# A change to a kernel

A Trainium2 kernel in Tile. Each change is traced through the code before it is run; then its result is given, and at the end why.

## The inputs

The reference program's inputs, by name, type and shape:

~~~text
L0_attn_x: float32 [8, 1024, 512]
L0_attn_W1: float32 [512, 3072]
L0_attn_b1: float32 [3072]
L0_attn_W2: float32 [1024, 512]
L0_attn_b2: float32 [512]
L0_attn_init_h: float32 [1024]
L0_ffn_gate_w: float32 [512, 32]
L0_ffn_shared_gate_w: float32 [512, 1024]
L0_ffn_shared_up_w: float32 [512, 1024]
L0_ffn_shared_down_w: float32 [1024, 512]
L0_ffn_routed_gate_w: float32 [32, 512, 1024]
L0_ffn_routed_up_w: float32 [32, 512, 1024]
L0_ffn_routed_down_w: float32 [32, 1024, 512]
~~~

## The kernel

This version passes the check below. Parts that the changes do not touch are left out, as marked.

~~~python
from contextlib import ExitStack
import concourse.bass as bass
import concourse.tile as tile
from concourse import mybir
from concourse.masks import make_identity
from concourse._compat import with_exitstack
FP = mybir.dt.float32
I32 = mybir.dt.int32
AF = mybir.ActivationFunctionType
ALU = mybir.AluOpType
AX = mybir.AxisListType
ET = mybir.EngineType
DRAM = bass.MemoryType.DRAM
PSUM = bass.MemoryType.PSUM
P = 128
T = 512
NT = T // P
C = 384
CT = C // P
# ... lines 20 to 23 left out
EPS = 1e-5
# ... lines 25 to 42 left out
):
    nc = tc.nc
    B, S, H = x.shape
    N = B * S
    DI = init_h.shape[0]
    E, _, I = rgate_w.shape
    KH = H // P
    NJ = DI // P
    NI = I // P
    NTILE = N // P
    NCHUNK = N // T
    CPS = S // T
    assert len(WIDTHS) == E and max(WIDTHS) <= C and list(WIDTHS) == sorted(WIDTHS, reverse=True)
    KOV = -(-(N - WIDTHS[-1]) // C)
    least = [sum(w + 1 for w in WIDTHS[E - m :]) for m in range(1, E + 1)]
    MAXOV = max(m + 1 + (N - n) // C for m, n in enumerate(least) if n <= N)
    NCOL = (E + MAXOV) * CT
    xf = x.rearrange("b s h -> (b s) h")
    of = out.rearrange("b s h -> (b s) h")
    const = ctx.enter_context(tc.tile_pool(name="const", bufs=1))
    dram = ctx.enter_context(tc.tile_pool(name="dram", bufs=1, space=DRAM))
    rec1 = dram.tile([N + 1, H], FP, name="rec1")
    rec2 = dram.tile([N + 1, 3 * H], FP, name="rec2")
    def work(name):
        return pools["work"].tile([P, 512], FP, tag="w", name=name)
    pools = {}
    ident = const.tile([P, P], FP, name="ident")
    make_identity(nc, ident)
    ones = const.tile([P, P], FP, name="ones")
# ... lines 72 to 75 left out
        base=0, channel_multiplier=-1,
    )
    later = []
    def iota(name, n, step, base, cm=0):
        tf = const.tile([P, n], FP, name=name)
        def fill():
            ti = const.tile([P, n], I32, name=name + "_i", tag="iota_i")
            nc.gpsimd.iota(ti, pattern=[[step, n]], base=base, channel_multiplier=cm)
            nc.vector.tensor_copy(tf, ti)
        later.append(fill)
        return tf
    NIO = max(NCOL, P)
    desc = iota("desc", E, -1, E)
    iot = iota("iot", NIO, 1, 0)
    thr = iota("thr", KOV, C, 0)
    wid = const.tile([P, E], FP, name="wid")
# ... lines 92 to 98 stand in the diff
    b2b = const.tile([P, H], FP, name="b2b")
    carry = const.tile([P, NJ], FP, name="carry")
    rank = const.tile([P, NTILE], FP, name="rank")
    emax = const.tile([P, NTILE], FP, name="emax")
    idx = const.tile([P, NCOL], I32, name="idx")
# ... lines 104 to 120 left out
        def weight(self, tag):
            q = "gud".index(tag)
            w = self.alloc_w([P, KH * I], f"{self.name}_w{tag}")
            w = w.rearrange("p (k f) -> p k f", k=(KH, KH, NI)[q])
            self.src = self.src or self.w_src()
            nc.sync.dma_start(out=w, in_=self.src[q].rearrange("(k p) f -> p k f", p=P))
            self.wt.append(w)
# ... lines 128 to 140 left out
        def gather_in(self):
            self.xs = self._gather(rec1, H, "xs")
        def gather_rest(self):
            self.rest = self._gather(rec2, 3 * H, "rest")
        def transpose(self, t):
            if t >= len(self.tiles):
                return
            n = self.tiles[t][1]
            if t == 0:
                self.xsT = self.alloc([P, KH, C], "xsT", f"{self.name}_xsT")
            ps = work(f"{self.name}_tp{t}")
            for k in range(KH):
                nc.tensor.transpose(
                    ps[:, k * P : k * P + n], self.xs[t][:n, k * P : (k + 1) * P], ident[:n, :n]
                )
            nc.vector.tensor_copy(
                self.xsT[:, :, t * P : t * P + n],
                ps.rearrange("p (k q) -> p k q", k=KH)[:, :, :n],
            )
# ... lines 160 to 220 left out
    def alloc2(shape, tag, name):
        bufs = {"xs": 2 * CT, "xsT": 2, "sig": 2, "h": 3, "z": 3, "s": 2, "yT": 2, "rest": CT + 1}
        pool = pools["in" if tag in ("xs", "xsT") else "by"]
        return pool.tile(shape, FP, tag=tag, name=name, bufs=bufs[tag])
    chunks = [
        Chunk(
            alloc2, alloc_w, f"e{e}", [idx[:, e * CT + t : e * CT + t + 1] for t in range(CT)],
            WIDTHS[e], lambda e=e: expert(eid[0:1, e : e + 1]),
# ... lines 229 to 237 stand in the diff
    KQ = KH // 2
    cols = {
        "f": (W1, DI), "i": (W1, 2 * DI), "h": (W1, 0), "g": (sgate_w, 0), "u": (sup_w, 0),
# ... lines 241 to 247 stand in the diff
    one = c1.enter_context(tc.tile_pool(name="one", bufs=1))
    ps_u = c1.enter_context(tc.tile_pool(name="ps_u", bufs=1, space=PSUM))
    pools["work"] = c1.enter_context(tc.tile_pool(name="ps_p", bufs=1, space=PSUM))
# ... lines 251 to 253 left out
    jp = cj.enter_context(tc.tile_pool(name="jp", bufs=2, side="right"))
    ps_b = cj.enter_context(tc.tile_pool(name="ps_b", bufs=3, space=PSUM, side="right"))
    ps_x = cj.enter_context(tc.tile_pool(name="ps_x", bufs=1, space=PSUM, side="right"))
    now = 0
    steps = {}
    def at(slot, what, *args):
        assert slot >= now
        steps.setdefault(slot, []).append(lambda: what(*args))
    xnTs = {}
    class Prep:
# ... lines 264 to 266 left out
        def load(self, t):
            i = self.c * NT + t
            x_t = xp.tile([P, H], FP, tag="x", name=f"x{i}")
            nc.sync.dma_start(out=x_t, in_=xf[i * P : (i + 1) * P, :])
            self.xs[t] = x_t
        def stats(self, t):
# ... lines 273 to 289 stand in the diff
                ALU.subtract, ALU.mult,
            )
# ... lines 292 to 298 stand in the diff
                )
            nc.scalar.copy(
                xnTs[self.c][:, :, t * P : (t + 1) * P],
                tp.rearrange("p (k q) -> p k q", k=KH),
            )
        def router(self):
# ... lines 305 to 335 left out
        def scale(self, t):
            i = self.c * NT + t
            xn = self.xs.pop(t)
            nc.vector.tensor_scalar(xn, xn, self.sc[:, t : t + 1], None, ALU.mult)
# ... lines 340 to 355 stand in the diff
    vrow = const.tile([4 * NJ, P], FP, name="vrow")
    nc.sync.dma_start(out=vrow[0 : 3 * NJ, :], in_=b1.rearrange("(c p) -> c p", p=P))
# ... lines 358 to 366 stand in the diff
        )
    for n in range(3):
        load(n)
# ... lines 370 to 386 stand in the diff
    sums = {}
    def sum_tile(n):
        sums[n] = jp.tile([P, 4, KQ, P], FP, tag="sums", name=f"sums{n}", bufs=3)
    def combine(n, q):
        if q == 0:
            sum_tile(n)
        s = sums[n]
        A11, A12, A21, A22 = blocks(n)
# ... lines 395 to 403 stand in the diff
        nc.sync.dma_start(
            out=sdram[n % JC][:, :], in_=sums[n].rearrange("p s k f -> p (s k f)")
        )
    def fetch(n):
        sum_tile(n)
        nc.sync.dma_start(
            out=sums[n].rearrange("p s k f -> p (s k f)"), in_=sdram[n % JC][:, :]
        )
# ... lines 412 to 424 stand in the diff
        B11, B12, B21, B22 = (
            b[:, k : k + KQ, m : m + HT] for k in (0, KQ) for m in (0, HT)
        )
        o = jp.tile([P, KQ, HT], FP, tag=f"t{q}", name=f"t{q}_{c}", bufs=1)
        l, r = {
            1: lambda: (B12, B11), 2: lambda: (B22, tsum[c, 1]),
            3: lambda: (B22, B12), 4: lambda: (B21, tsum[c, 2]),
        }[q]()
        nc.vector.tensor_tensor(o, l, r, ALU.subtract)
        tsum[c, q] = o
    for c in range(1, NCHUNK):
# ... lines 436 to 444 stand in the diff
        def B(k, m):
            return b[:, k * KQ : (k + 1) * KQ, m * HT : (m + 1) * HT]
        lhs, rhs, bank = {
# ... lines 448 to 462 left out
        ps = banks[n, bank][:, :HT]
# ... lines 464 to 469 left out
        def part(tag, bufs):
            o = jp.tile([P, HT], FP, tag=tag, name=f"{tag}{n}", bufs=bufs)
            outs[n, tag] = o
            return o
        def evict(o, block):
# ... lines 475 to 485 stand in the diff
        def join(eng, out, *tags):
            l, r = (outs.pop((n, tag)) for tag in tags)
            at(now + 1, lambda: eng.tensor_tensor(out, l, r, ALU.add))
        if name == "P2":
# ... lines 490 to 503 stand in the diff
            natural.pop(n)
    ORDER = (("P1", 0), ("P4", 2), ("P5", 0), ("P7", 1), ("P2", 0), ("P6", 0), ("P3", 0))
    rnn_h, ffn_h = {}, {}
    class Cell:
        def __init__(self, c, p):
            self.c, self.p = c, p
# ... lines 510 to 516 stand in the diff
        def less(self, v):
            v = getattr(self, v)
            nc.gpsimd.tensor_tensor(v, self.m, v, ALU.subtract)
        def exp(self, v):
# ... lines 521 to 525 left out
        def total(self):
            self.d = self.tmp("d")
            nc.vector.tensor_tensor(self.d, self.i, self.f, ALU.add)
        def invert(self, s):
            nc.vector.reciprocal(self.d[:, s, :], self.d[:, s, :])
        def divide(self, v):
# ... lines 532 to 538 stand in the diff
        def value(self):
            nc.vector.scalar_tensor_tensor(self.h, self.e, 0.5, self.h, ALU.min, ALU.add)
        def weighed(self):
            nc.vector.tensor_tensor(self.f, self.f, self.h, ALU.mult)
        def scan(self, s):
# ... lines 544 to 550 stand in the diff
                h[:, s, :], self.i[:, s, :], self.f[:, s, :], start[:, j : j + 1],
                ALU.mult, ALU.add,
# ... lines 553 to 593 stand in the diff
    def out_block(half, k, m):
        w = (W2, sdown_w)[half].rearrange("(q k p) f -> p q k f", k=2, p=P)
# ... lines 596 to 610 stand in the diff
            1: lambda: (B12, B11), 3: lambda: (B22, B12),
# ... lines 612 to 627 stand in the diff
        u, name = next(out_next, (None, None))
        if u is None:
            return
        half = u[1]
        o = out_w[u, name] = out_tile(f"w{name}_{half}")
        if name in ("P1", "P2", "P3"):
            k, m = {"P1": (0, 0), "P2": (1, 0), "P3": (1, 1)}[name]
            nc.sync.dma_start(out=o, in_=out_block(half, k, m))
        else:
            q = {"P5": 1, "P6": 2, "P7": 3, "P4": 4}[name]
            nc.sync.dma_start(out=o.rearrange("p q f -> p (q f)"), in_=tdram[half, q][:, :])
    HALF = 2 * P
    def out_part(c, half, p):
        h = (rnn_h, ffn_h)[half][c, p]
        return [h[:, k, m * HALF : (m + 1) * HALF] for m in range(2) for k in range(2)]
    def out_combine(c, half, q, p):
        if p == 0:
            out_s[q] = op.tile([P, NP, HALF], FP, tag=f"s{q}", name=f"s{q}_{c}_{half}")
        A11, A12, A21, A22 = out_part(c, half, p)
        o = out_s[q][:, p, :]
        eng, l, r, op_ = {
# ... lines 649 to 651 left out
            4: lambda: (nc.vector, A12, out_s[2][:, p, :], ALU.subtract),
        }[q]()
        eng.tensor_tensor(o, l, r, op_)
# ... lines 655 to 714 stand in the diff
            return xp.tile(shape, FP, tag="x", name=name)
        def bc(self, ap, n):
            return ap.unsqueeze(2).to_broadcast([P, ap.shape[1], n])
        def rep(self, ap, n):
            return ap.unsqueeze(1).to_broadcast([P, n, ap.shape[1]])
        run = None
        oos = []
        def ranks(self, q):
            G = self.G
            q *= G
            oh = self.big([P, G, E], f"ohd{q}")
            nc.vector.tensor_tensor(
# ... lines 727 to 732 stand in the diff
                nc.vector.tensor_copy(prev[:, 0, :], self.run)
            for i in range(1, G):
# ... lines 735 to 742 stand in the diff
            )
# ... lines 744 to 807 stand in the diff
            far = one.tile([P, NTILE], FP, name="fars")
# ... lines 809 to 860 stand in the diff
    first.normal(NT - 1)
    first.transpose(NT - 1)
    vps = work("vps")
    nc.tensor.transpose(vps[:, : 4 * NJ], vrow, ident[: 4 * NJ, : 4 * NJ])
    vec = const.tile([P, 4 * NJ], FP, name="vec")
# ... lines 866 to 872 left out
    nc.vector.tensor_scalar(ginit, ge, 1.0, None, ALU.add)
# ... lines 874 to 928 stand in the diff
        while filled < due(now):
            next(fill)
# ... lines 931 to 933 left out
    pools["wa"] = c2.enter_context(
        tc.tile_pool(name="wa", bufs=1, side="right", reuse_waits="tile")
    )
    pools["in"] = c2.enter_context(
        tc.tile_pool(name="in2", bufs=2, side="right", reuse_waits="tile")
    )
    ps_w = ctx.enter_context(
# ... lines 941 to 962 stand in the diff
        tc.tile_pool(name="ps_acc", bufs=4, space=PSUM, reuse_waits="tile")
    )
    with ExitStack() as c3:
        pools["wb"] = c3.enter_context(tc.tile_pool(name="wb", bufs=1, reuse_waits="tile"))
        pools["by"] = c3.enter_context(tc.tile_pool(name="by", bufs=2, reuse_waits="tile"))
# ... lines 968 to 984 left out
    with tc.tile_pool(name="wo", bufs=3) as wo, tc.tile_pool(name="so", bufs=3) as so:
# ... lines 986 to 1012 left out
def kernel(**inputs):
# ... lines 1014 to 1020 left out
    for name in _INS:
        a = _np.ascontiguousarray(inputs[name])
        arrays[f"in_{name}_dram"] = a
        args.append(nc.dram_tensor(f"in_{name}_dram", a.shape, _mybir.dt.from_np(a.dtype), kind="ExternalInput").ap())
    for i, (shape, dtype) in enumerate(_OUTS):
        dt = _mybir.dt.from_np(_np.dtype(dtype))
        args.append(nc.dram_tensor(f"out_{i}_dram", shape, dt, kind="ExternalOutput").ap())
# ... lines 1028 to 1032 left out
~~~

## The check

Each version is built for the chip and then run in the instruction-level simulator with its race detector on. The run must end, and the outputs must be finite and agree with the reference within bounds. A version can fail by a data race, a semaphore race, a deadlock, NaN or inf, wrong values, a read of memory that it has not written, or a refusal by the build. The simulator fills memory that was never written with NaN and refuses most reads of bytes that still belong to an earlier tile. Tile gives a tile its slot at its first write; tiles of one tag take their slots in the order in which the code first writes them, while other ready work may be reordered; a deadlock over slots is found when the kernel is built.

## Change 1, to the kernel above

~~~diff
--- before.py
+++ after.py
@@ -92,7 +92,7 @@
     def widths(first, last):
         for e in range(first, last):
             nc.vector.memset(wid[:, e : e + 1], float(WIDTHS[e]))
-    tokm = iota("tokm", NTILE, P, -N, cm=1)
+    tok = iota("tok", NTILE, P, 0, cm=1)
     mhalf = const.tile([P, NT], FP, name="mhalf")
     nc.vector.memset(mhalf, -0.5)
     gw = const.tile([P, KH, E], FP, name="gw")
@@ -229,9 +229,13 @@
         )
         for e in range(E)
     ]
-    KINDS = "fihgu"
     NP = DI // (2 * P)
-    JC = NP * len(KINDS)
+    JOBS = [
+        (int(pair), kind)
+        for word in "0fih 1fih 0gu 2fih 1gu 3fih 2gu 3gu".split()
+        for pair, kinds in [(word[0], word[1:])] for kind in kinds
+    ]
+    JC = len(JOBS)
     SC = 7 * JC
     NJOB = NCHUNK * JC
     HT = T // 2
@@ -241,7 +245,7 @@
     }
     sdram = [dram.tile([P, 4 * KQ * P], FP, name=f"sdram{q}") for q in range(JC)]
     c1 = ExitStack()
-    hp = c1.enter_context(tc.tile_pool(name="hp", bufs=10))
+    hp = c1.enter_context(tc.tile_pool(name="hp", bufs=1))
     xp = c1.enter_context(tc.tile_pool(name="xp", bufs=5))
     op = c1.enter_context(tc.tile_pool(name="op", bufs=1))
     sm = c1.enter_context(tc.tile_pool(name="sm", bufs=2))
@@ -273,17 +277,20 @@
             i = self.c * NT + t
             if t == 0:
                 self.mv = sm.tile([P, NT, 2], FP, tag="mv", name=f"mv{self.c}")
+                self.rs = sm.tile([P, NT], FP, tag="rs", name=f"rs{self.c}")
             st = sm.tile([P, 6], FP, tag="st", name=f"st{i}")
             nc.vector.bn_stats(st, self.xs[t])
             nc.vector.bn_aggr(self.mv[:, t, :], st)
-            nc.sync.dma_start(out=rec2[i * P : (i + 1) * P, :H], in_=self.xs[t])
-            if t == 0:
-                self.rs = sm.tile([P, NT], FP, tag="rs", name=f"rs{self.c}")
-            n = 1 if self.c == 0 else NT
-            if (t + 1) % n == 0:
-                rs = self.rs[:, t + 1 - n : t + 1]
-                nc.vector.tensor_scalar(rs, self.mv[:, t + 1 - n : t + 1, 1], EPS, None, ALU.add)
-                nc.gpsimd.tensor_tensor(rs, rs, mhalf[:, :n], ALU.pow)
+        def variance(self, t, n):
+            nc.vector.tensor_scalar(
+                self.rs[:, t : t + n], self.mv[:, t : t + n, 1], EPS, None, ALU.add
+            )
+        def spread(self, t, n):
+            rs = self.rs[:, t : t + n]
+            nc.gpsimd.tensor_tensor(rs, rs, mhalf[:, :n], ALU.pow)
+        def keep(self):
+            rows = slice(self.c * T, (self.c + 1) * T)
+            nc.sync.dma_start(out=rec2[rows, :H], in_=xf[rows, :])
         def normal(self, t):
             nc.vector.tensor_scalar(
                 self.xs[t], self.xs[t], self.mv[:, t, 0:1], self.rs[:, t : t + 1],
@@ -292,7 +299,10 @@
         def transpose(self, t):
             if t == 0:
                 xnTs[self.c] = jp.tile([P, KH, T], FP, tag="xnT", name=f"xnT{self.c}")
-            tp = work(f"tp{self.c * NT + t}")
+            if self.c or t > 1:
+                tp = work(f"tp{self.c * NT + t}")
+            else:
+                tp = ps_x.tile([P, 512], FP, tag=f"x{t}", name=f"tp{t}")
             for k in range(KH):
                 nc.tensor.transpose(
                     tp[:, k * P : (k + 1) * P], self.xs[t][:, k * P : (k + 1) * P], ident
@@ -340,16 +350,18 @@
             at(now + 2, lambda: nc.sync.dma_start(out=rec1[i * P : (i + 1) * P, :], in_=xn))
         def plan(self, g):
             for t in range(NT):
-                late = 16 if g == 0 else 0
-                at(g + 2 + 2 * t + late, self.load, t)
-                at(g + (12, 14, 16, 18)[t] + late, self.stats, t)
-                at(g + (50, 52, 54, 56)[t], self.normal, t)
-                at(g + (52, 54, 56, 58)[t], self.transpose, t)
-                at(g + (120, 122, 124, 126)[t], self.scale, t)
-            at(g + 66, self.router)
-            at(g + 78, self.logits)
-            at(g + 81, self.choose)
-            at(g + 107, self.score)
+                at(g + 50 + 2 * t, self.load, t)
+                at(g + 70 + 2 * t, self.stats, t)
+                at(g + 106 + 2 * t, self.normal, t)
+                at(g + 108 + 2 * t, self.transpose, t)
+                at(g + 133 + t, self.scale, t)
+            at(g + 60, self.keep)
+            at(g + 78, self.variance, 0, NT)
+            at(g + 82, self.spread, 0, NT)
+            at(g + 118, self.router)
+            at(g + 126, self.logits)
+            at(g + 128, self.choose)
+            at(g + 132, self.score)
     first = Prep(0)
     for t in range(NT):
         first.load(t)
@@ -358,9 +370,9 @@
     nc.sync.dma_start(out=vrow[3 * NJ :, :], in_=init_h.rearrange("(c p) -> c p", p=P))
     natural = {}
     def load(n):
-        q = n % JC
-        src, base = cols[KINDS[q % 5]]
-        base += q // 5 * 2 * P
+        p, kind = JOBS[n % JC]
+        src, base = cols[kind]
+        base += p * 2 * P
         w = natural[n] = jp.tile([P, KH, 2 * P], FP, tag="nat", name=f"nat{n}", bufs=4)
         nc.sync.dma_start(
             out=w, in_=src[:, base : base + 2 * P].rearrange("(k p) f -> p k f", p=P)
@@ -370,17 +382,17 @@
     nc.sync.dma_start(out=gw, in_=gate_w.rearrange("(k p) e -> p k e", p=P))
     def zero_rows():
         nc.sync.dma_start(out=b2b, in_=b2.unsqueeze(0).to_broadcast([P, H]))
-        zrow = op.tile([1, H], FP, tag="o", name="zrow", bufs=4)
+        zrow = op.tile([1, H], FP, tag="ea", name="zrow")
         nc.vector.memset(zrow, 0.0)
         nc.gpsimd.dma_start(out=rec1[N : N + 1, :], in_=zrow)
         for q in range(3):
             nc.gpsimd.dma_start(out=rec2[N : N + 1, q * H : (q + 1) * H], in_=zrow)
-    at(60, zero_rows)
+    at(30, zero_rows)
     at(4, later[0])
     for k, fill in enumerate(later[1:]):
-        at(16 + 4 * k, fill)
+        at(36 + 4 * k, fill)
     for k in range(4):
-        at(50 + 3 * k, widths, k * E // 4, (k + 1) * E // 4)
+        at(60 + 3 * k, widths, k * E // 4, (k + 1) * E // 4)
     def blocks(n):
         w = natural[n]
         return [w[:, k : k + KQ, m : m + P] for m in (0, P) for k in (0, KQ)]
@@ -395,9 +407,9 @@
         if q == 0:
             nc.gpsimd.tensor_tensor(s[:, 0], A21, A22, ALU.add)
         elif q == 1:
-            nc.vector.tensor_tensor(s[:, 1], s[:, 0], A11, ALU.subtract)
+            nc.gpsimd.tensor_tensor(s[:, 1], s[:, 0], A11, ALU.subtract)
         elif q == 3:
-            nc.vector.tensor_tensor(s[:, 3], A12, s[:, 1], ALU.subtract)
+            nc.gpsimd.tensor_tensor(s[:, 3], A12, s[:, 1], ALU.subtract)
         else:
             nc.gpsimd.tensor_tensor(s[:, 2], A11, A21, ALU.subtract)
     def save(n):
@@ -412,13 +424,12 @@
     for n in range(NJOB):
         if n >= 3:
             at(7 * (n - 2) + 2, load, n)
-        if n >= 2 * JC:
+        if n >= JC:
             at(7 * (n - 2) + 4, fetch, n)
-        elif n:
-            for q, s in ((0, 1), (1, 3), (3, 4), (2, 5)):
-                at(7 * (n - 1) + s, combine, n, q)
-        if n // JC == 1:
-            at(7 * n, save, n)
+        else:
+            for q, s in ((0, 0), (1, 2), (3, 4), (2, 5)):
+                at(7 * n + s, combine, n, q)
+            at(7 * n + 10, save, n)
     tsum = {}
     def t_sum(c, q):
         b = xnTs[c]
@@ -436,9 +447,35 @@
         for q, s in ((1, -5), (2, -2), (3, 3), (4, 8)):
             at(SC * c + s, t_sum, c, q)
     outs, banks = {}, {}
+    def out_of(n):
+        c, q = divmod(n, JC)
+        p, kind = JOBS[q]
+        outs[n] = jp.tile([P, 2, T], FP, tag="out", name=f"{kind}{c}_{p}", bufs=7)
+        return outs[n]
+    def bias(n, block):
+        p, kind = JOBS[n % JC]
+        col = "hfi".index(kind) * NJ + 2 * p + block
+        return vec[:, col : col + 1]
+    def plain(n, s):
+        kind = JOBS[n % JC][1]
+        for m in (s, s + 1) if s == 6 else (s,):
+            block, k = divmod(m, KH)
+            if k == 0:
+                banks[n, block] = ps_b.tile([P, 512], FP, tag="b", name=f"b{block}_{n}")
+            ps = banks[n, block]
+            nc.tensor.matmul(
+                ps, lhsT=natural[n][:, k, block * P : (block + 1) * P], rhs=xnTs[0][:, k, :],
+                start=(k == 0), stop=(k == KH - 1),
+            )
+            if k == KH - 1:
+                o = outs[n] if block else out_of(n)
+                if kind in "gu":
+                    nc.scalar.copy(o[:, block, :], ps)
+                else:
+                    nc.scalar.activation(o[:, block, :], ps, AF.Identity, bias=bias(n, block))
     def multiply(name, n):
-        c, q = divmod(n, JC)
-        p, kind = q // 5, KINDS[q % 5]
+        c = n // JC
+        kind = JOBS[n % JC][1]
         A11, A12, A21, A22 = blocks(n)
         S = sums.get(n)
         b = xnTs[c]
@@ -475,11 +512,9 @@
             if block is None or kind in "gu":
                 nc.scalar.copy(o, ps)
             else:
-                g = "hfi".index(kind)
-                col = g * NJ + 2 * p + block
-                nc.scalar.activation(o, ps, AF.Identity, bias=vec[:, col : col + 1])
+                nc.scalar.activation(o, ps, AF.Identity, bias=bias(n, block))
         if name == "P1":
-            outs[n] = jp.tile([P, 2, T], FP, tag="out", name=f"{kind}{c}_{p}", bufs=7)
+            out_of(n)
             evict(part("p1", 2), 0)
             return
         o = outs[n]
@@ -490,14 +525,14 @@
             evict(part("a", 2), None)
             join(nc.vector, o[:, 0, :HT], "a", "p1")
         elif name == "P5":
-            evict(part("p5", 3), None)
+            evict(part("p5", 2), None)
         elif name == "P6":
             evict(part("u2", 2), 0)
         elif name == "P3":
             evict(part("c", 2), None)
             join(nc.vector, o[:, 0, HT:], "c", "u2")
         elif name == "P7":
-            evict(part("u3", 1), 1)
+            evict(part("u3", 2), 1)
             join(nc.gpsimd, o[:, 1, HT:], "u3", "p5")
         elif name == "P4":
             evict(o[:, 1, :HT], 1)
@@ -510,7 +545,7 @@
         def tmp(self, tag):
             return jp.tile([P, 2, T], FP, tag=tag, name=f"{tag}{self.c}_{self.p}", bufs=1)
         def low(self):
-            n = JC * self.c + 5 * self.p
+            n = JC * self.c + JOBS.index((self.p, "f"))
             self.f, self.i, self.h = (outs[n + q] for q in range(3))
             self.m = self.tmp("m")
             nc.vector.scalar_tensor_tensor(self.m, self.f, 0.0, self.i, ALU.min, ALU.min)
@@ -532,7 +567,7 @@
             v = getattr(self, v)
             nc.vector.tensor_tensor(v, v, self.d, ALU.mult)
         def sigmoid(self):
-            self.e = self.tmp("e")
+            self.e = self.tmp("m")
             nc.scalar.activation(self.e, self.h, AF.Sigmoid)
         def positive(self):
             nc.scalar.activation(self.h, self.h, AF.Relu)
@@ -544,7 +579,7 @@
             c, p = self.c, self.p
             j = 2 * p + s
             if s == 0:
-                rnn_h[c, p] = hp.tile([P, 2, T], FP, tag="h", name=f"h{c}_{p}")
+                rnn_h[c, p] = hp.tile([P, 2, T], FP, tag="r", name=f"h{c}_{p}", bufs=5)
             h = rnn_h[c, p]
             start = ginit if c % CPS == 0 else carry
             nc.vector.tensor_tensor_scan(
@@ -553,41 +588,42 @@
             )
             if (c + 1) % CPS:
                 nc.vector.tensor_copy(carry[:, j : j + 1], h[:, s, T - 1 : T])
-        def plan(self, g):
+        def plan(self):
+            g = SC * self.c + 7 * JOBS.index((self.p, "f"))
             for slot, what, *args in (
-                (23, self.low), (24, self.less, "f"), (24, self.less, "i"),
-                (25, self.exp, "m"), (27, self.exp, "f"), (29, self.exp, "i"),
-                (30, self.weigh, "f"), (31, self.weigh, "i"), (34, self.total),
-                (35, self.invert, 0), (37, self.sigmoid), (38, self.positive),
-                (38, self.invert, 1), (41, self.value), (42, self.weighed),
-                (43, self.divide, "f"), (44, self.divide, "i"),
-                (45, self.scan, 0), (46, self.scan, 1),
+                (24, self.low), (25, self.less, "f"), (25, self.less, "i"),
+                (26, self.exp, "m"), (28, self.exp, "f"), (30, self.exp, "i"),
+                (31, self.weigh, "f"), (32, self.weigh, "i"), (35, self.total),
+                (36, self.invert, 0), (38, self.sigmoid), (39, self.positive),
+                (39, self.invert, 1), (42, self.value), (43, self.weighed),
+                (44, self.divide, "f"), (45, self.divide, "i"),
+                (46, self.scan, 0), (47, self.scan, 1),
             ):
                 at(g + slot, what, *args)
     class Hidden:
         def __init__(self, c, p):
             self.c, self.p = c, p
-            self.n = JC * c + 5 * p + 3
+            self.n = JC * c + JOBS.index((p, "g"))
         def sigmoid(self):
             self.sig = jp.tile([P, 2, T], FP, tag="m", name=f"ssig{self.c}_{self.p}", bufs=1)
             nc.scalar.activation(self.sig, outs[self.n], AF.Sigmoid)
         def silu(self):
             nc.vector.tensor_tensor(self.sig, self.sig, outs[self.n], ALU.mult)
         def up(self):
-            h = hp.tile([P, 2, T], FP, tag="h", name=f"sh{self.c}_{self.p}")
+            h = hp.tile([P, 2, T], FP, tag="s", name=f"sh{self.c}_{self.p}", bufs=6)
             nc.vector.tensor_tensor(h, self.sig, outs[self.n + 1], ALU.mult)
             ffn_h[self.c, self.p] = h
-        def plan(self, g):
-            at(g + 39, self.sigmoid)
-            at(g + 48, self.silu)
-            at(g + 49, self.up)
+        def plan(self):
+            g = 7 * self.n
+            at(g + 25, self.sigmoid)
+            at(g + 28, self.silu)
+            at(g + 30, self.up)
     for c in range(NCHUNK):
         if c + 1 < NCHUNK:
             Prep(c + 1).plan(SC * c)
         for p in range(NP):
-            g = SC * c + 7 * 5 * p
-            Cell(c, p).plan(g)
-            Hidden(c, p).plan(g)
+            Cell(c, p).plan()
+            Hidden(c, p).plan()
     HC = H // 2
     UNIT = ("P1", "P2", "P6", "P5", "P7", "P3", "P4")
     tdram = {}
@@ -596,15 +632,12 @@
         return w[:, :, k, m * HC : (m + 1) * HC]
     def out_tile(name):
         return op.tile([P, NP, HC], FP, tag="wo", name=name, bufs=3)
-    def out_load(half):
-        blks = []
-        for k in range(2):
-            for m in range(2):
-                w = hp.tile([P, NP, HC], FP, tag="h", name=f"wo{half}_{k}{m}")
-                nc.sync.dma_start(out=w, in_=out_block(half, k, m))
-                blks.append(w)
-        out_blks[half] = blks
     out_blks = {}
+    def out_load(half, k, m):
+        tag, bufs = (("r", 5), ("s", 6))[half]
+        w = hp.tile([P, NP, HC], FP, tag=tag, name=f"wo{half}_{k}{m}", bufs=bufs)
+        nc.sync.dma_start(out=w, in_=out_block(half, k, m))
+        out_blks.setdefault(half, []).append(w)
     def out_sum(half, q):
         B11, B12, B21, B22 = out_blks[half][:4]
         l, r = {
@@ -612,16 +645,17 @@
             2: lambda: (B22, out_blks[half][4]), 4: lambda: (B21, out_blks[half][5]),
         }[q]()
         o = out_tile(f"ot{half}_{q}")
-        nc.gpsimd.tensor_tensor(o, l, r, ALU.subtract)
+        nc.vector.tensor_tensor(o, l, r, ALU.subtract)
         if q in (1, 2):
             out_blks[half].append(o)
         d = tdram[half, q] = dram.tile([P, NP * HC], FP, name=f"tdram{half}_{q}")
         at(now + 3, lambda: nc.sync.dma_start(out=d[:, :], in_=o.rearrange("p q f -> p (q f)")))
-    for half in range(2):
-        at(16 + 40 * half, out_load, half)
+    for half, (a, b) in enumerate(((6, 18), (14, 40))):
+        for k in range(4):
+            at(a + 2 * k, out_load, half, *divmod(k, 2))
         for k, q in enumerate((1, 2, 4, 3)):
-            at(28 + 40 * half + 4 * k, out_sum, half, q)
-    units = [(c, half, q) for c in range(NCHUNK) for half in range(2) for q in range(2)]
+            at(b + 5 * k, out_sum, half, q)
+    units = [(c, half) for c in range(NCHUNK) for half in range(2)]
     out_w, out_s = {}, {}
     out_next = iter([(u, name) for u in units for name in UNIT])
     def out_fetch():
@@ -655,60 +689,71 @@
     for c in range(NCHUNK):
         g = SC * (c + 1)
         fast = c == NCHUNK - 1
-        for k, q in enumerate((1, 2, 3, 4)):
-            for p in range(NP):
-                j = 4 * k + p
-                at(g + (12 + j // 2 if fast else 14 + j), out_combine, c, 0, q, p)
-                at(g + (38 + j // 2 if fast else 64 + j), out_combine, c, 1, q, p)
-    def store_out(o, i, half):
-        nc.sync.dma_start(
-            out=rec2[i * P : (i + 1) * P, (half + 1) * H : (half + 2) * H], in_=o
-        )
+        for p in range(NP):
+            for q in range(1, 5):
+                if p == NP - 1:
+                    slot = (1, 2, 4, 6)[q - 1]
+                else:
+                    slot = (110, 112, 122, 132)[q - 1] + p - SC
+                at(g + slot, out_combine, c, 0, q, p)
+                if fast:
+                    slot = (20, 22, 26, 30)[q - 1] + p // 2
+                else:
+                    slot = (42, 44, 52, 61)[q - 1] + p
+                at(g + slot, out_combine, c, 1, q, p)
     def project_out():
         for n, u in enumerate(units):
-            c, half, q = u
+            c, half = u
             chain, side = (
-                ps_u.tile([P, 512], FP, tag=f"u{(n + k) % 2}", name=f"u{k}_{n}") for k in range(2)
-            )
-            i = [c * NT + q, c * NT + q + 2]
-            o = [op.tile([P, H], FP, tag="o", name=f"o{half}_{j}", bufs=4) for j in i]
+                ps_u.tile([P, 2, HC], FP, tag=f"u{(n + k) % 2}", name=f"u{k}_{n}")
+                for k in range(2)
+            )
+            o = [op.tile([P, 2, H], FP, tag=f"o{m}", name=f"o{half}_{c}_{m}") for m in range(2)]
             part = {}
-            def evict(name, ps, bufs=1):
-                t = part[name] = op.tile([P, HC], FP, tag="e" + name, name=f"{name}_{n}", bufs=bufs)
+            def evict(name, ps):
+                t = part[name] = op.tile([P, 2, HC], FP, tag="e" + name[0], name=f"{name}_{n}")
                 nc.scalar.copy(t, ps)
+            def store(m):
+                i = (c * NT + 2 * m) * P
+                rows = rec2[i : i + 2 * P, (half + 1) * H : (half + 2) * H]
+                nc.sync.dma_start(out=rows.rearrange("(q p) f -> p q f", p=P), in_=o[m])
             for name in UNIT:
                 w = out_w.pop((u, name))
-                ps = (side if name in ("P2", "P5", "P3") else chain)[:, :HC]
-                for p in range(NP):
-                    if name in ("P1", "P2", "P4"):
-                        lhs = out_part(c, half, p)[{"P1": 0, "P2": 1, "P4": 3}[name]]
-                    else:
-                        lhs = out_s[{"P5": 1, "P6": 2, "P7": 3, "P3": 4}[name]][:, p, :]
-                    nc.tensor.matmul(
-                        ps, lhsT=lhs[:, q * P : (q + 1) * P], rhs=w[:, p, :],
-                        start=(p == 0 and name in ("P1", "P2", "P5")), stop=(p == NP - 1),
-                        skip_group_check=True,
-                    )
-                    if p == NP - 1:
-                        if name == "P1":
-                            evict("p1", ps)
-                        elif name == "P2":
-                            nc.vector.tensor_tensor(o[0][:, :HC], ps, part["p1"], ALU.add)
-                        elif name == "P6":
-                            evict("u2", ps)
-                        elif name == "P5":
-                            evict("p5", ps)
-                        elif name == "P7":
-                            evict("u3", ps)
-                            nc.gpsimd.tensor_tensor(o[1][:, HC:], part["u3"], part["p5"], ALU.add)
-                        elif name == "P3":
-                            nc.vector.tensor_tensor(o[0][:, HC:], ps, part["u2"], ALU.add)
-                            at(now + 2, store_out, o[0], i[0], half)
+                ps = side if name in ("P2", "P5", "P3") else chain
+                for q in range(2):
+                    for p in range(NP):
+                        if name in ("P1", "P2", "P4"):
+                            lhs = out_part(c, half, p)[{"P1": 0, "P2": 1, "P4": 3}[name]]
                         else:
-                            nc.scalar.copy(o[1][:, :HC], ps)
-                            at(now + 2, store_out, o[1], i[1], half)
-                        out_fetch()
-                    yield
+                            lhs = out_s[{"P5": 1, "P6": 2, "P7": 3, "P3": 4}[name]][:, p, :]
+                        nc.tensor.matmul(
+                            ps[:, q, :], lhsT=lhs[:, q * P : (q + 1) * P], rhs=w[:, p, :],
+                            start=(q == 0 and p == 0 and name in ("P1", "P2", "P5")),
+                            stop=(p == NP - 1),
+                            skip_group_check=True,
+                        )
+                        if q == 1 and p == NP - 1:
+                            if name == "P1":
+                                evict("a1", ps)
+                            elif name == "P2":
+                                nc.vector.tensor_tensor(o[0][:, :, :HC], ps, part["a1"], ALU.add)
+                            elif name == "P6":
+                                evict("a2", ps)
+                            elif name == "P5":
+                                evict("b5", ps)
+                            elif name == "P7":
+                                nc.scalar.copy(o[1][:, :, HC:], ps)
+                                nc.gpsimd.tensor_tensor(
+                                    o[1][:, :, HC:], o[1][:, :, HC:], part["b5"], ALU.add
+                                )
+                            elif name == "P3":
+                                nc.vector.tensor_tensor(o[0][:, :, HC:], ps, part["a2"], ALU.add)
+                                at(now + 2, store, 0)
+                            else:
+                                nc.scalar.copy(o[1][:, :, :HC], ps)
+                                at(now + 2, store, 1)
+                            out_fetch()
+                        yield
     class Dispatch:
         G = 16
         def big(self, shape, name):
@@ -727,6 +772,7 @@
                 oh, self.bc(emax[:, q : q + G], E), self.rep(desc, G), ALU.is_equal
             )
             prev = self.big([P, G, E], f"prev{q}")
+            yield
             if self.run is None:
                 nc.vector.memset(prev[:, 0, :], 0.0)
             else:
@@ -735,8 +781,13 @@
                 nc.vector.tensor_tensor(
                     prev[:, i, :], prev[:, i - 1, :], oh[:, i - 1, :], ALU.add
                 )
+                if i % 4 == 3:
+                    yield
             self.run = sm.tile([P, E], FP, name=f"run{q}", tag="run")
             nc.vector.tensor_tensor(self.run, prev[:, G - 1, :], oh[:, G - 1, :], ALU.add)
+            yield
+            yield
+            yield
             ps = work(f"bef{q}")
             nc.tensor.matmul(
                 ps, lhsT=upper, rhs=oh.rearrange("p t e -> p (t e)"), start=True, stop=False
@@ -744,64 +795,78 @@
             nc.tensor.matmul(
                 ps, lhsT=ones, rhs=prev.rearrange("p t e -> p (t e)"), start=False, stop=True
             )
+            yield
+            yield
             nc.vector.tensor_tensor(
                 prev, ps.rearrange("p (t e) -> p t e", t=G), oh, ALU.mult
             )
+            yield
             nc.vector.tensor_reduce(rank[:, q : q + G], prev, AX.X, ALU.add)
+            yield
+            if q + G == NTILE:
+                self.totals = work("cps")
+                nc.tensor.matmul(
+                    self.totals[:, :E], lhsT=ones, rhs=self.run, start=True, stop=True
+                )
+                yield
+                yield
+        def by_halves(self, to, name, n, first, *then):
+            m = to.shape[1]
+            for q, k in ((0, m // 2), (m // 2, m - m // 2)):
+                sq = self.big([P, k, n], f"{name}{q}")
+                first(sq, q, k)
+                yield
+                for by in then:
+                    nc.vector.tensor_tensor(sq, sq, self.rep(by, k), ALU.mult)
+                    yield
+                nc.vector.tensor_reduce(to[:, q : q + k], sq, AX.X, ALU.add)
+                yield
         def places(self):
-            one, bc, rep, big = self.one, self.bc, self.rep, self.big
-            ps = work("cps")
-            nc.tensor.matmul(ps[:, :E], lhsT=ones, rhs=self.run, start=True, stop=True)
+            one, bc, rep = self.one, self.bc, self.rep
             self.cnt = cnt = one.tile([P, E], FP, name="cnt")
-            nc.vector.tensor_copy(cnt, ps[:, :E])
+            nc.vector.tensor_copy(cnt, self.totals[:, :E])
             key = one.tile([P, E], FP, name="key")
             nc.vector.scalar_tensor_tensor(key, cnt, float(E), desc, ALU.mult, ALU.add)
+            yield
             self.pos = pos = one.tile([P, E], FP, name="pos")
             self.we = one.tile([P, E], FP, name="we")
             ee = one.tile([P, E], FP, name="ee")
-            HE = E // 2
-            for q in (0, HE):
-                sq = big([P, HE, E], f"gt{q}")
-                nc.vector.tensor_tensor(sq, rep(key, HE), bc(key[:, q : q + HE], E), ALU.is_gt)
-                nc.vector.tensor_reduce(pos[:, q : q + HE], sq, AX.X, ALU.add)
-            for q in (0, HE):
-                sq = big([P, HE, E], f"at{q}")
-                nc.vector.tensor_tensor(sq, rep(pos, HE), bc(iot[:, q : q + HE], E), ALU.is_equal)
-                nc.vector.tensor_tensor(sq, sq, rep(iot[:, :E], HE), ALU.mult)
-                nc.vector.tensor_reduce(ee[:, q : q + HE], sq, AX.X, ALU.add)
+            yield from self.by_halves(pos, "gt", E, lambda o, q, k: nc.vector.tensor_tensor(
+                o, rep(key, k), bc(key[:, q : q + k], E), ALU.is_gt
+            ))
+            yield from self.by_halves(ee, "at", E, lambda o, q, k: nc.vector.tensor_tensor(
+                o, rep(pos, k), bc(iot[:, q : q + k], E), ALU.is_equal
+            ), iot[:, :E])
             nc.vector.tensor_copy(eid, ee)
-            for q in (0, HE):
-                sq = big([P, HE, E], f"wd{q}")
-                nc.vector.tensor_tensor(sq, bc(pos[:, q : q + HE], E), rep(iot[:, :E], HE), ALU.is_equal)
-                nc.vector.tensor_tensor(sq, sq, rep(wid, HE), ALU.mult)
-                nc.vector.tensor_reduce(self.we[:, q : q + HE], sq, AX.X, ALU.add)
+            yield from self.by_halves(self.we, "wd", E, lambda o, q, k: nc.vector.tensor_tensor(
+                o, bc(pos[:, q : q + k], E), rep(iot[:, :E], k), ALU.is_equal
+            ), wid)
         def further(self):
-            one, bc, rep, big = self.one, self.bc, self.rep, self.big
+            one, bc, rep = self.one, self.bc, self.rep
             rest = one.tile([P, E], FP, name="left")
             nc.vector.tensor_tensor(rest, self.cnt, self.we, ALU.subtract)
             extra = one.tile([P, E], FP, name="extra")
-            HE = E // 2
-            for q in (0, HE):
-                gt = big([P, HE, KOV], f"ov{q}")
-                nc.vector.tensor_tensor(gt, bc(rest[:, q : q + HE], KOV), rep(thr, HE), ALU.is_gt)
-                nc.vector.tensor_reduce(extra[:, q : q + HE], gt, AX.X, ALU.add)
+            yield from self.by_halves(extra, "ov", KOV, lambda o, q, k: nc.vector.tensor_tensor(
+                o, bc(rest[:, q : q + k], KOV), rep(thr, k), ALU.is_gt
+            ))
             incl = one.tile([P, E], FP, name="incl")
             nc.vector.tensor_tensor_scan(incl, ones[:, :E], extra, 0.0, ALU.mult, ALU.add)
             nc.vector.tensor_copy(nov, incl[:, E - 1 : E])
+            yield
             oe = one.tile([P, MAXOV], FP, name="oe")
-            HO = MAXOV // 2
-            for q, n in ((0, HO), (HO, MAXOV - HO)):
-                le = big([P, n, E], f"le{q}")
-                nc.vector.tensor_tensor(le, rep(incl, n), bc(iot[:, q : q + n], E), ALU.is_le)
-                nc.vector.tensor_reduce(oe[:, q : q + n], le, AX.X, ALU.add)
+            yield from self.by_halves(oe, "le", E, lambda o, q, k: nc.vector.tensor_tensor(
+                o, rep(incl, k), bc(iot[:, q : q + k], E), ALU.is_le
+            ))
             nc.vector.tensor_scalar(oe, oe, float(E - 1), None, ALU.min)
             nc.vector.tensor_copy(ovexp, oe)
+            yield
             self.far = far = one.tile([P, E], FP, name="far")
             nc.vector.tensor_tensor(far, incl, extra, ALU.subtract)
             nc.vector.tensor_scalar(far, far, float(E), float(C), ALU.add, ALU.mult)
             nc.vector.tensor_tensor(far, far, self.we, ALU.subtract)
             self.near = near = one.tile([P, E], FP, name="near")
             nc.vector.scalar_tensor_tensor(near, self.pos, 512.0, self.we, ALU.mult, ALU.add)
+            yield
         def slots(self):
             bc, rep, big, one, G = self.bc, self.rep, self.big, self.one, self.G
             near = one.tile([P, NTILE], FP, name="nears")
@@ -809,52 +874,75 @@
             for q in range(0, NTILE, G):
                 oh = big([P, G, E], f"sel{q}")
                 nc.vector.tensor_tensor(oh, bc(emax[:, q : q + G], E), rep(desc, G), ALU.is_equal)
+                yield
                 for to, of_e in ((near, self.near), (far, self.far)):
                     v = big([P, G, E], f"val{q}")
                     nc.vector.tensor_tensor(v, oh, rep(of_e, G), ALU.mult)
+                    yield
                     nc.vector.tensor_reduce(to[:, q : q + G], v, AX.X, ALU.add)
-            def integer(name, src, op, by):
+                    yield
+            def integer(name, by_name, src, op, by):
                 i = one.tile([P, NTILE], I32, name=name + "_i", tag="int", bufs=2)
                 nc.vector.tensor_scalar(i, src, by, None, op)
-                f = one.tile([P, NTILE], FP, name=name)
+                f = one.tile([P, NTILE], FP, name=name, tag="as" + by_name)
                 nc.vector.tensor_copy(f, i)
                 return f
             both = one.tile([P, NTILE], I32, name="both")
             nc.vector.tensor_copy(both, near)
-            place = integer("place", both, ALU.logical_shift_right, 9)
-            width = integer("width", both, ALU.bitwise_and, 511)
+            place = integer("place", "col", both, ALU.logical_shift_right, 9)
+            width = integer("width", "lo", both, ALU.bitwise_and, 511)
+            yield
             nc.vector.tensor_scalar(place, place, float(C), None, ALU.mult)
             nc.vector.tensor_tensor(far, far, place, ALU.subtract)
             nc.vector.tensor_tensor(width, rank, width, ALU.is_ge)
             nc.vector.tensor_tensor(far, far, width, ALU.mult)
+            yield
             nc.vector.tensor_tensor(far, far, place, ALU.add)
             nc.vector.tensor_tensor(far, far, rank, ALU.add)
             slot = one.tile([P, NTILE], I32, name="slot")
             nc.vector.tensor_copy(slot, far)
-            self.col = integer("col", slot, ALU.logical_shift_right, 7)
-            self.lo = integer("lo", slot, ALU.bitwise_and, P - 1)
-        def row(self, i):
-            oo = self.big([P, P + NCOL], f"oo{i}")
-            nc.vector.tensor_scalar(
-                oo[:, :P], iot[:, :P], self.lo[:, i : i + 1], None, ALU.is_equal
-            )
-            nc.vector.tensor_scalar(
-                oo[:, P:], iot[:, :NCOL], self.col[:, i : i + 1], tokm[:, i : i + 1],
-                ALU.is_equal, ALU.mult,
-            )
-            self.oos.append(oo)
+            yield
+            col = integer("col", "col", slot, ALU.logical_shift_right, 7)
+            lo = integer("lo", "lo", slot, ALU.bitwise_and, P - 1)
+            nc.vector.scalar_tensor_tensor(col, lo, float(NCOL), col, ALU.mult, ALU.add)
+            self.cell = one.tile([P, NTILE], I32, name="cell")
+            nc.vector.tensor_copy(self.cell, col)
+            yield
+        NTAB = 8
+        def clear(self):
+            self.tabs = [
+                dram.tile([P * NCOL, 1], FP, name=f"tab{k}") for k in range(self.NTAB)
+            ]
+            empty = self.big([P, NCOL], "empty")
+            nc.vector.memset(empty, float(N))
+            for tab in self.tabs:
+                nc.sync.dma_start(out=tab.rearrange("(p c) o -> p (c o)", p=P), in_=empty)
         def enter(self, i):
-            if i == 0:
-                self.tab = work("tab")
-            oo = self.oos.pop(0)
-            nc.tensor.matmul(
-                self.tab[:, :NCOL], lhsT=oo[:, :P], rhs=oo[:, P:],
-                start=(i == 0), stop=(i == NTILE - 1),
-            )
-            if i == NTILE - 1:
-                nc.vector.tensor_scalar(idx, self.tab[:, :NCOL], float(N), None, ALU.add)
+            nc.gpsimd.indirect_dma_start(
+                out=self.tabs[i % self.NTAB][:, :],
+                out_offset=bass.IndirectOffsetOnAxis(ap=self.cell[:, i : i + 1], axis=0),
+                in_=tok[:, i : i + 1], in_offset=None,
+            )
+        def collect(self):
+            n = self.NTAB // 2
+            self.two = [self.big([P, 2, NCOL], f"two{k}") for k in range(n)]
+            for k, tab in enumerate(self.tabs):
+                nc.sync.dma_start(
+                    out=self.two[k // 2][:, k % 2, :],
+                    in_=tab.rearrange("(p c) o -> p (c o)", p=P),
+                )
+        def merge(self, which):
+            two = self.two
+            if which < 2:
+                nc.vector.tensor_tensor(two[which], two[which], two[which + 2], ALU.min)
+            elif which == 2:
+                nc.vector.tensor_tensor(two[0], two[0], two[1], ALU.min)
+            else:
+                nc.vector.tensor_tensor(idx, two[0][:, 0, :], two[0][:, 1, :], ALU.min)
     for t in range(NT):
         first.stats(t)
+        first.variance(t, 1)
+        first.spread(t, 1)
         if t:
             first.normal(t - 1)
             first.transpose(t - 1)
@@ -874,55 +962,55 @@
     nc.vector.reciprocal(ginit, ginit)
     nc.vector.tensor_tensor(ge, ge, ginit, ALU.mult)
     nc.vector.scalar_tensor_tensor(ginit, h0, 0.0, ge, ALU.max, ALU.add)
-    for q in (0, 1, 3, 2):
-        combine(0, q)
-    for q in range(1, 5):
-        t_sum(0, q)
-    at(2, first.router)
-    at(6, first.logits)
-    at(9, first.choose)
-    at(12, first.score)
+    at(8, first.keep)
+    at(5, first.router)
+    at(8, first.logits)
+    at(11, first.choose)
+    at(14, first.score)
     for t in range(NT):
-        at(13 + t, first.scale, t)
+        at(15 + t, first.scale, t)
     d = Dispatch()
     d.one = one
     GC = d.G // NT
+    def spread_out(gen):
+        if next(gen, gen) is not gen:
+            at(now + 1, spread_out, gen)
+    at(SC + 10, d.clear)
     for q in range(NCHUNK // GC - 1):
-        at(SC * GC * (q + 1) - 13, d.ranks, q)
+        at(SC * GC * (q + 1), lambda q=q: spread_out(d.ranks(q)))
     last = SC * (NCHUNK - 1)
-    for slot, what in (
-        (12, lambda: d.ranks(NCHUNK // GC - 1)), (18, d.places), (47, d.further), (53, d.slots),
-    ):
-        at(last + slot, what)
-    def enter(i):
-        d.enter(i)
-        if i == NTILE - 1:
-            pools["work"] = ps_w
-            chunks[0].gather_in()
-    for i in range(NTILE):
-        if i < 24:
-            slot = last + (82 + i // 2 if i < 12 else 117 + (i - 12) // 2)
-        else:
-            slot = last + SC + 8 + (i - 24)
-        at(slot, d.row, i)
-        at(slot + 3, enter, i)
+    def table():
+        for part in (d.ranks(NCHUNK // GC - 1), d.places(), d.further(), d.slots()):
+            yield from part
+        for i in range(NTILE):
+            at(now + 2 + i, d.enter, i)
+        at(now + NTILE + 4, d.collect)
+        for which in range(4):
+            at(now + NTILE + 13 + which // 2, d.merge, which)
+        at(max(now + NTILE + 16, END + 1), chunks[0].gather_in)
+    at(last - 1, lambda: spread_out(table()))
     fill = project_out()
     PER = len(UNIT) * NP * 2
-    START = 18
-    END = SC * NCHUNK + START
+    END = SC * NCHUNK + 18
+    RATE = 7 / 3
     filled = 0
     def due(slot):
         c, s = divmod(slot, SC)
         if c == 0:
             return 0
-        part = min(max(s - START + 1, 0) / 58, 1) + min(max(s - 76, 0) / 70, 1)
+        s -= 1
+        if c == NCHUNK:
+            return int(2 * (c - 1) * PER + min(max(RATE * s, 0), 2 * PER))
+        part = min(max(s / 62, 0), 1) + min(max((s - 62) / 74, 0), 1)
         return int((2 * (c - 1) + part) * PER)
     for k in range(3):
         at(SC - 12 + 2 * k, out_fetch)
     for now in range(END):
         name, back = ORDER[now % 7]
         n = now // 7 - back
-        if 0 <= n < NJOB:
+        if now < SC:
+            plain(now // 7, now % 7)
+        elif JC <= n < NJOB:
             multiply(name, n)
         for step in steps.pop(now, ()):
             step()
@@ -941,22 +1029,25 @@
         tc.tile_pool(name="ps_w", bufs=4, space=PSUM, side="right", reuse_waits="tile")
     )
     chunks[0].weight("g")
-    TAIL = 48
-    for k in range(TAIL):
-        now = END + k
+    k = 0
+    while filled < 2 * NCHUNK * PER:
+        now += 1
         for step in steps.pop(now, ()):
             step()
-        for _ in range(2 * PER * k // TAIL, 2 * PER * (k + 1) // TAIL):
+        while filled < due(now):
             next(fill)
-        if k in (8, 36):
-            chunks[0].weight("ud"[k // 36])
-        t = k - (TAIL - CT)
-        if t >= 0:
-            chunks[0].transpose(t)
+            filled += 1
+        k += 1
+        if k in (6, 26):
+            chunks[0].weight("ud"[k // 26])
+    next(fill, None)
     while steps:
         now += 1
         for step in steps.pop(now, ()):
             step()
+    pools["work"] = ps_w
+    for t in range(CT):
+        chunks[0].transpose(t)
     order.close()
     c1.close()
     pools["acc"] = ctx.enter_context(
~~~

### Trace

**1. Hunks in diff order.**
- `tokm` becomes `tok` (values 0..N-1).
- `KINDS` becomes `JOBS`: 3+3+2+3+2+3+2+2 = 20 entries, JC = 20, SC = 140.
- `hp` is split into tags "r" (5) and "s" (6).
- Prep is split into `stats`/`variance`/`spread`, and `keep` copies DRAM to DRAM.
- The first two transposes use `ps_x` tags x0/x1; `plan` slots move.
- `load` is indexed by `JOBS`; `zrow` moves to tag "ea".
- `combine` moves to gpsimd. The first chunk is multiplied plainly, and sums are saved for all n < 20 and fetched from n = 20.
- Cell and Hidden get new slots, with `e` in tag "m".
- `out_load` is issued per block and `out_sum` moves to vector.
- `units` are (c, half); `ps_u` tiles are `[P, 2, HC]`, `o` tiles `[P, 2, H]` under tags o0/o1, and `store` is a closure.
- Dispatch becomes generators; the table is scattered through DRAM `tab0..7`.
- `due` gets new rates, and the tail loop is rewritten.

**2. Jobs.** The indices are 0f,0i,0h = 0,1,2; 1f = 3; 0g,0u = 6,7; 2f = 8; 1g = 11; 3f = 13; 2g = 16; 3g = 18. `low` reads `outs[n + q]` for f,i,h, consecutive in each word. `Hidden` reads n and n+1, consecutive in "gu". The last trip, 3g/3u = 18/19, stays inside JC. Consistent.

**3. Sums.** Could a fetch precede its save? `save` of n runs at 7n+10, so n = 0 at 10 and n = 19 at 143; `fetch` of n = 20 runs at 130 and of n = 39 at 263. Each fetch reads `sdram[n % JC]` at least 120 slots after its save. The three "sums" buffers near the seam are first written by 18 (126), 20 (130), 19 (133), 21 (137). Tile 18 is saved at 136, before 21 needs its slot. No hole there.

**4. Plain chunk.** Slots 7n..7n+6 issue 8 matmuls, with s = 6 taking m = 6 and 7. Block 0 ends at m = 3 and calls `out_of(n)`; block 1 ends at m = 7 and reuses `outs[n]`. Each block has its own bank with `start=(k == 0)`. The written bits are right.

**5. PSUM of the output products.** `[P, 2, HC]` in fp32, with KH = 4, H = 512 and HC = 256, is 2048 bytes, one bank. Could q = 1 lose q = 0's partial sum, or add to stale data? Only q = 0, p = 0 of P1, P2 and P5 has start. The Trainium skill's PSUM page says such a start clears the bits of the whole bank, and a later matmul without it overwrites where the bit is clear. So q = 1's first product overwrites columns 256..511, and q = 0 is already finished. P6, P7 and P4 add on the chain bank; P3 adds onto P5 on the side bank. The evicted values match the old formulas: P2+a1, (P5+P3)+a2, U3+b5, U3+P4.

**6. Small tags.** "ea" holds a1 until P2, then a2 from P6 until P3; "eb" holds b5 from P5 to P7. Keys and reads agree. `zrow` at slot 30 is read by its DMAs well before the first evict after slot 140.

**7. Table scatter.** `cell = lo*NCOL + col` matches the view `(p c)`. The gpsimd indirect DMA names one cell per partition, and token slots differ, so no index repeats within one DMA. Cleared cells hold N and the tokens are smaller, so the min over 8 tables keeps the token. Clear, scatter and collect access the same DRAM tiles, which Tile orders.

**8. Closure in `project_out`.** `store(m)` reads `c`, `half` and `o`. These are locals of the generator, rebound at each unit by `c, half = u` and `o = [op.tile(...) ...]`. It runs late: `at(now + 2, store, 1)`. The old code passed `o[1], i[1], half` as arguments. Does any unit change fall inside those two slots?

PER = 7·4·2 = 56 with NP = 4 (pairs 0..3 in `JOBS`). The 56th `next(fill)` schedules `store(1)`; the 57th rebinds the names. In each slot, steps run before the fills.

**9. Middle chunk, c = 1.** With s = slot - 140 - 1, `due` reaches 56 at s = 62, local slot 63, so `store(1)` runs at 65. Local 64 gives 1 + 1/74, int(56.76) = 56: no advance. Local 65 gives int(57.5) = 57, but its steps run first, so the store precedes the rebinding. The second unit ends at s = 136, local 137, with its store at 139; the next advance is at local 3 of the following chunk. Closed here, narrowly.

**10. Last chunk, slots from SC*NCHUNK on.** The branch `c == NCHUNK` uses `RATE * s` with RATE = 7/3. Local 24 has s = 23: 53. Local 25 has s = 24: 56, so P4 finishes and `store(1)` is set for local 27. Local 26 has s = 25: int(58.33) = 58, so the 57th and 58th `next(fill)` run. The generator enters unit (last c, half 1), setting `half = 1` and `o` to two new tiles. END is local 18, so this lies in the tail loop, which has the same order.

At local 27 `store(1)` runs with the new `o[1]`, named `o1_{c}_1`. Its first write is P7's `nc.scalar.copy(o[1][:, :, HC:], ps)` at q = 1, p = 3, the unit's 40th step. At local 27 only steps up to 58, the second of that unit, have been traced. The DMA therefore reads a tile that nothing has written.

**11. Consequence and neighbours.** The half-0 `o[1]` of the last chunk is never stored, so rows 256..511 of that chunk, columns H..2H of `rec2`, stay unwritten and `gather_rest` would meet NaN later. `store(0)` in the same unit is safe: P3 ends at step 48, near local 22, its store is at 24, and due there is 53, below 57. The final unit is safe too: `next(fill, None)` ends the loop without rebinding.

**12. Weighing.** The late-bound `o` is fixed at trace time, so it occurs on every schedule. The first thing met is a store reading an unwritten tile; the missing rows come after it. The builder might instead refuse or stall on a read of a tile without a slot, but a read of unwritten memory is the forecast.

Verdict before the run: it reads memory that it has not written, or goes out of bounds (chance of passing: 4 in 100).

### Result

The version failed with a data race.

~~~text
RaceCondition: Single-core race (core 0)
READ(o1_15_1_19189) without proper synchronization with prior op WRITE(o0_15_1_19042) which is Activation instruction #2776, but this READ is only synchronized with Activation instructions through #2775. The current op is SDMA packets on HWDGE queue of SP (qSPDynamicHW) engines 0,1,2,3,4,5,6,7,8,9,10,11,12,13,14,15 (#1103 on engine 0).
Prior Instruction I-19180 : ACT TensorCopy wait:S[PE_49]>=6490 out=[dt.float32@o0_15_1_19042_set:[[1024, 128], [512, 2], [1, 256]]] in=[dt.float32@u0_30_19039_set:[[512, 128], [1, 512]]]  update:S[Activation_49]++1
Current Instruction I-19194 :  SP DMACopy out=[dt.float32@rec2_61_set+12190720:[[1536, 128], [196608, 2], [1, 512]]] in=[dt.float32@o1_15_1_19189_set:[[1024, 128], [512, 2], [1, 512]]] queue=qSPDynamicHW mode=Copy oob_is_err=True cce_op=AluOpType.bypass single_packet=False ant_dge_precooked=True  update:S[DMAHW7_49]+=16
~~~

## Trying a fix

Step 10 found it. I-19180 is P4's copy into `o0_15_1`; I-19194 reads the later unit's `o1_15_1` and targets `rec2` offset 12190720 = 7936*1536 + 1024, half 1's columns. `store` needs its own unit's `c`, `half` and `o`, bound when defined.

~~~diff
--- before.py
+++ after.py
@@ -714,5 +714,5 @@
                 t = part[name] = op.tile([P, 2, HC], FP, tag="e" + name[0], name=f"{name}_{n}")
                 nc.scalar.copy(t, ps)
-            def store(m):
+            def store(m, c=c, half=half, o=o):
                 i = (c * NT + 2 * m) * P
                 rows = rec2[i : i + 2 * P, (half + 1) * H : (half + 2) * H]
~~~

Each unit defines its own `store` after `c`, `half` and `o` are set, so the defaults hold that unit's tiles, and the store at local slot 27 follows its writers. It is also traced before the next unit's P7 first writes tag `o1`, so the single slot cannot stall. No memory is added. The remaining risk is a fault hidden later: the final unit, the table gather or the expert phase. Chance of passing: 85 in 100.

The patched version passed the check.

The run ended with finite outputs within the bounds; the patched version was not run on a chip. It does not show which pacing branches needed the binding, since every unit gets it. The patch cures the fault: both stores keep their `at(now + 2, ...)` slots, and each takes its own unit's tile and rows. It adds no wait by hand and gives up no part of the change. The printed code shows no other place that needs mending.

## Why change 1 failed

A closure reads a generator's locals when it is called, so a store deferred by `at` belongs to its unit only while those locals stand; defaults are fixed at the `def`. The old kernel passed `o[1], i[1], half` as arguments at scheduling. Why the read is synchronized through #2775 is not shown. By the code a chip would be harmed too (not run): half 0 of rows 7936 to 8191 is never stored.

The trace in hindsight. Steps 8 to 10 reached the cause. Step 12 chose the wrong kind: "a read of unwritten memory is the forecast". It took a tile without a writer for bytes without a writer.

The printed line `op.tile([P, 2, H], FP, tag=f"o{m}", ...)` in a pool of `bufs=1` leaves both units' `o[1]` the same bytes, half of which P4's ACT copy had written two slots earlier. A DMA that names a tile with no writer has nothing of that tile to wait for, and the check lists a data race as its own failure. The trace never asked which bytes the read would land on. That the race report would come before a refusal of a stale tile is shown only by the message.

Step 11's NaN in `gather_rest` was never reached.

To carry over. When a deferred callback reads the locals of an enclosing function or generator, check in every pacing branch whether they can be rebound before the callback runs. If it then names an unwritten tile in a tag whose slots are reused, check which earlier write to those bytes the read fails to wait for.
